# A change to a kernel

A Trainium2 kernel in Tile for eight cores. Each change is traced through the code before it is run; then its result is given, and at the end why.

## The inputs

From the reference program:

~~~python
kernel_name = 'mk_perceiver_d1_seqx_r4_ec94cd'
~~~

The reference program's inputs, by name, type and shape, before any split over the cores:

~~~text
x: bfloat16 [4, 64, 256]
ctx_1024: bfloat16 [4, 1024, 256]
L0_xattn_Wq: bfloat16 [256, 1024]
L0_xattn_Wk: bfloat16 [256, 1024]
L0_xattn_Wv: bfloat16 [256, 1024]
L0_xattn_Wo: bfloat16 [1024, 256]
L0_xattn_bo: bfloat16 [256]
L0_attn_Wq: bfloat16 [256, 256]
L0_attn_Wk: bfloat16 [256, 256]
L0_attn_Wv: bfloat16 [256, 256]
L0_attn_rel_bias_table: bfloat16 [1023, 16]
L0_attn_ln_gamma: bfloat16 [256]
L0_attn_ln_beta: bfloat16 [256]
L0_ffn_Wq: bfloat16 [16, 256, 16]
L0_ffn_Wk: bfloat16 [16, 256, 16]
L0_ffn_Wv: bfloat16 [16, 256, 16]
L0_ffn_gate_W: bfloat16 [256, 8]
L0_ffn_W1: bfloat16 [8, 256, 1024]
L0_ffn_b1: bfloat16 [8, 1024]
L0_ffn_W2: bfloat16 [8, 1024, 256]
L0_ffn_b2: bfloat16 [8, 256]
L0_ffn_ln1_g: bfloat16 [256]
L0_ffn_ln1_b: bfloat16 [256]
L0_ffn_ln2_g: bfloat16 [256]
L0_ffn_ln2_b: bfloat16 [256]
~~~

## The kernel

This version passes the check below.

~~~python
from contextlib import ExitStack
from concourse import mybir
import concourse.bass as bass
from concourse.replica_groups import get_cc_xor_peer_info
BF = mybir.dt.bfloat16
F = mybir.dt.float32
FR = mybir.dt.float32r
ACT = mybir.ActivationFunctionType
OP = mybir.AluOpType
AX = mybir.AxisListType
ET = mybir.EngineType
GROUPS = [list(range(8))]
def input_shard_spec():
    ab = ("core_a", "core_b")
    return {
        "x": (ab, None, None),
        "ctx_1024": (ab, None, None),
        "L0_xattn_Wq": (None, "hbm"),
        "L0_xattn_Wk": (None, "hbm"),
        "L0_xattn_Wv": (None, "hbm"),
        "L0_xattn_Wo": ("hbm", None),
    }
def kernel(tc, ins, outs):
    nc = tc.nc
    V, S, G, T = nc.vector, nc.scalar, nc.gpsimd, nc.tensor
    S.preload_act_table_set("natural_log_exp_and_others")
    with tc.sbuf_pool(name="w", bufs=1) as wp, tc.sbuf_pool(name="a", bufs=1) as ap_, tc.sbuf_pool(name="r", bufs=2) as rp, \
            tc.manual_schedule(engines={ET.PE, ET.Activation, ET.DVE, ET.SP}), ExitStack() as stack:
        def wt(shape, dt, name):
            return wp.tile(shape, dt, name=name)
        def at(shape, dt, name):
            return ap_.tile(shape, dt, name=name)
        def rt(shape, dt, name):
            return rp.tile(shape, dt, name=name)
        peer = at([64, 256], F, "peer")
        ev3 = at([32, 8, 256], BF, "ev3")
        cc = stack.enter_context(tc.collective(replica_groups=GROUPS, shared_outs=[peer[:], ev3[:]], sems=2))
        ld = nc.sync.dma_start
        x_sb = wt([64, 256], BF, "x_sb")
        ld(x_sb[:], ins["x"][0])
        wk = wt([128, 2, 512], BF, "wk")
        ld(wk[:], ins["L0_xattn_Wk"].rearrange("(k p) f -> p k f", p=128))
        wq = wt([128, 2, 512], BF, "wq")
        ld(wq[:], ins["L0_xattn_Wq"].rearrange("(k p) f -> p k f", p=128))
        cv = ins["ctx_1024"][0].rearrange("(t p) d -> p t d", p=128)
        ctx = []
        for q in range(2):
            c_ = wt([128, 4, 256], BF, f"ctx{q}")
            ld(c_[:], cv[:, 4 * q:4 * q + 4])
            ctx.append(c_)
        wv = wt([128, 2, 512], BF, "wv")
        ld(wv[:], ins["L0_xattn_Wv"].rearrange("(k p) f -> p k f", p=128))
        wo = wt([128, 4, 256], BF, "wo")
        ld(wo[:], ins["L0_xattn_Wo"].rearrange("(k p) f -> p k f", p=128))
        def bcast_row(name, nm, n=64):
            t = wt([n, 256], BF, nm)
            ld(t[:], bass.AP(tensor=ins[name], offset=0, ap=[[0, n], [1, 256]]))
            return t
        bo = bcast_row("L0_xattn_bo", "bo")
        waT = []
        for nm in ("q", "k", "v"):
            t = wt([128, 2, 256], BF, "wa" + nm)
            ld(t[:], ins["L0_attn_W" + nm].rearrange("(k p) f -> p k f", p=128))
            waT.append(t)
        brow = wt([64, 64, 16], BF, "brow")
        ld(brow[:].rearrange("p i h -> p (i h)"), bass.AP(tensor=ins["L0_attn_rel_bias_table"], offset=0, ap=[[16, 64], [1, 1024]]))
        ag, ab = bcast_row("L0_attn_ln_gamma", "ag"), bcast_row("L0_attn_ln_beta", "ab")
        wf = []
        for nm in ("q", "k", "v"):
            t = wt([128, 2, 16, 16], BF, "wf" + nm)
            for k in range(2):
                ld(t[:, k], ins["L0_ffn_W" + nm][:, k * 128:(k + 1) * 128, :].rearrange("h p f -> p h f"))
            wf.append(t)
        onesb = wt([128, 512], BF, "onesb")
        V.memset(onesb[:], 1.0)
        ones = wt([128, 128], F, "ones")
        V.memset(ones[:], 1.0)
        eps = wt([128, 1], F, "eps")
        V.memset(eps[:], 1e-5)
        zf = wt([128, 288], F, "zf")
        V.memset(zf[:], 0.0)
        idb = wt([128, 128], BF, "idb")
        G.affine_select(out=idb[:], in_=onesb[:, 0:128], pattern=[[-1, 128]], compare_op=OP.is_equal, fill=0.0, base=0, channel_multiplier=1)
        pv = nc.vector.partition_id()
        par = pv % 2
        ps_ = nc.scalar.partition_id()
        spar = ps_ % 2
        def stats(src, bn=None):
            n = src.shape[0]
            if bn is None:
                bn = rt([64, 6], F, "bn")
                V.bn_stats(bn[0:n], src)
            mv = rt([64, 2], F, "mv")
            V.bn_aggr(mv[0:n], bn[0:n])
            lv = rt([64, 1], F, "lv")
            S.activation(lv[0:n], mv[0:n, 1:2], ACT.Ln, bias=eps[0:n], scale=1.0)
            rs = rt([64, 1], F, "rs")
            S.activation(rs[0:n], lv[0:n], ACT.Exp, scale=-0.5)
            return mv[0:n, 0:1], rs[0:n]
        part = at([64, 256], F, "part")
        xb = at([64, 256], F, "xb")
        QT = [at([128, 2, 128], BF, f"QT{t}") for t in range(4)]
        ctxT = [[at([128, 512], BF, f"ctxT{q}{k}") for k in range(2)] for q in range(2)]
        with tc.psum_pool(name="psS", bufs=2) as pS:
          with tc.psum_pool(name="psU", bufs=4) as pU:
            def ut(shape, dt=F):
                return pU.tile(shape, dt, name="u")
            scr = pS.tile([128, 1024], F, name="s")
            Qp = pS.tile([128, 2, 2, 2, 2, 64], F, name="s")
            def warm(n, w=512):
                for i in range(n):
                    T.matmul(scr[:, 0:w], onesb[:, 0:128], onesb[:, 0:w], start=True, stop=True)
            warm(6)
            wkp = [ut([128, 2, 256], BF) for h in range(2)]
            def wk_tr(h):
                for c in range(2):
                    for k in range(2):
                        T.transpose(wkp[h][:, c, k * 128:(k + 1) * 128], wk[:, k, (2 * h + c) * 128:(2 * h + c + 1) * 128], idb[:])
            wk_tr(0)
            mu, rs = stats(x_sb[:])
            xn = at([64, 256], BF, "xn")
            V.tensor_scalar(xn[:], x_sb[:], mu, rs, op0=OP.subtract, op1=OP.mult)
            xnp = ut([128, 2, 64], BF)
            for k in range(2):
                T.transpose(xnp[:, k], xn[:, k * 128:(k + 1) * 128], idb[0:64, 0:64])
            wk_tr(1)
            wkT = [at([128, 2, 256], BF, f"wkT{h}") for h in range(2)]
            S.copy(wkT[0][:], wkp[0][:])
            xnT = at([128, 2, 64], BF, "xnT")
            V.tensor_copy(xnT[:], xnp[:])
            V.tensor_copy(wkT[1][:], wkp[1][:])
            qp = ut([128, 4, 64])
            for c in range(4):
                for k in range(2):
                    T.matmul(qp[:, c], wq[:, k, c * 128:(c + 1) * 128], xnT[:, k], start=(k == 0), stop=(k == 1))
            qT = at([128, 4, 64], BF, "qT")
            S.activation(qT[:], qp[:], ACT.Copy, scale=0.125)
            ctp = {}
            def qk(t):
                pr, h = t // 2, t % 2
                for c in range(2):
                    for k in range(2):
                        T.matmul(Qp[:, pr, h, k, c], wkT[h][64 * pr:64 * pr + 64, c, k * 128:(k + 1) * 128], qT[64 * pr:64 * pr + 64, 2 * h + c], start=True, stop=True)
            def qev(t, eng):
                eng(QT[t][:], Qp[:, t // 2, t % 2].rearrange("p k c i -> p k (c i)"))
            def ctx_tr(q, k):
                ctp[q, k] = ut([128, 4, 128], BF)
                for t in range(4):
                    T.transpose(ctp[q, k][:, t], ctx[q][:, t, k * 128:(k + 1) * 128], idb[:])
            def ctx_ev(q, k, eng):
                eng(ctxT[q][k][:], ctp[q, k][:].rearrange("p a b -> p (a b)"))
            ctx_tr(0, 0)
            ctx_tr(0, 1)
            for t in range(4):
                qk(t)
            ctx_tr(1, 0)
            ctx_tr(1, 1)
            ctx_ev(0, 0, V.tensor_copy)
            ctx_ev(0, 1, S.copy)
            qev(0, V.tensor_copy)
            ctx_ev(1, 0, V.tensor_copy)
            ctx_ev(1, 1, S.copy)
            qev(2, V.tensor_copy)
            qev(3, V.tensor_copy)
            qev(1, S.copy)
          with tc.psum_pool(name="psT", bufs=2) as pT, tc.psum_pool(name="psM", bufs=1) as pM:
            sps, P, sm, Pn, PTp, PT = {}, {}, {}, {}, {}, {}
            def sim(t, q):
                if q == 0:
                    sps[t] = pS.tile([128, 1024], F, name="s")
                for k in range(2):
                    T.matmul(sps[t][:, q * 512:(q + 1) * 512], QT[t][:, k], ctxT[q][k][:], start=(k == 0), stop=(k == 1))
            nms = {}
            def mxe(t, exp=True):
                nm = rt([128, 1], F, "nm")
                if t == 0:
                    nm2 = rt([128, 2], F, "nm2")
                    for q in range(2):
                        V.tensor_reduce(nm2[:, q:q + 1], sps[t][:, q * 512:(q + 1) * 512], axis=AX.X, op=OP.max, negate=True)
                    V.tensor_tensor(nm[:], nm2[:, 0:1], nm2[:, 1:2], op=OP.min)
                else:
                    V.tensor_reduce(nm[:], sps[t][:], axis=AX.X, op=OP.max, negate=True)
                nms[t] = nm
                if exp:
                    expo(t)
            def expo(t):
                P[t] = rt([128, 1024], BF, "P")
                sm[t] = rt([128, 1], F, "sm")
                S.activation(P[t][:], sps[t][:], ACT.Exp, bias=nms[t][:], scale=1.0, accum_out=sm[t][:])
            def norm(t):
                ri = rt([128, 1], F, "ri")
                V.reciprocal(ri[:], sm[t][:])
                Pn[t] = rt([128, 1024], BF, "Pn")
                V.tensor_scalar(Pn[t][:], P[t][:], ri[:], None, op0=OP.mult)
            def tr(t):
                PTp[t] = [pT.tile([128, 4, 128], BF, name="t") for q in range(2)]
                for j in range(8):
                    T.transpose(PTp[t][j // 4][:, j % 4], Pn[t][:, j * 128:(j + 1) * 128], idb[:])
                PT[t] = [rt([128, 4, 128], BF, f"PT{q}") for q in range(2)]
            def pev(t, q, eng):
                eng(PT[t][q][:], PTp[t][q][:])
            ZT = [at([128, 2, 128], BF, f"ZT{t}") for t in range(3)]
            zps = {}
            def zmm(t):
                zps[t] = pM.tile([128, 2, 128], F, name=f"m{t % 2}")
                for j in range(8):
                    for k in range(2):
                        T.matmul(zps[t][:, k], ctx[j // 4][:, j % 4, k * 128:(k + 1) * 128], PT[t][j // 4][:, j % 4], start=(j == 0 and k == 0), stop=(j == 7), skip_group_check=True)
            oT = [at([128, 2, 64], BF, f"oT{h}") for h in range(2)]
            ops = {}
            def out(pr, h, z):
                for c in range(2):
                    hd = 2 * (2 * h + c) + pr
                    for k in range(2):
                        T.matmul(ops[0][64 * pr:64 * pr + 64, h, c], wv[:, k, hd * 64:(hd + 1) * 64], z(k)[:, c * 64:c * 64 + 64], start=(k == 0), stop=(k == 1))
            sim(0, 0)
            sim(0, 1)
            sim(1, 0)
            sim(1, 1)
            WAps, WA = {}, {}
            def wa_tr(i, pool, name):
                WAps[i] = pool.tile([128, 2, 256], BF, name=name)
                for k in range(2):
                    for e in range(2):
                        T.transpose(WAps[i][:, k, e * 128:(e + 1) * 128], waT[i][:, e, k * 128:(k + 1) * 128], idb[:])
            def wa_ev(i):
                w = wt([128, 2, 256], BF, f"WA{i}")
                (S.copy if i == 2 else V.tensor_copy)(w[:], WAps[i][:])
                WA[i] = w[:]
            wa_tr(0, pM, "m0")
            wa_tr(1, pM, "m1")
            mxe(0)
            mxe(1)
            norm(0)
            sim(2, 0)
            sim(2, 1)
            tr(0)
            wa_ev(0)
            wa_ev(1)
            norm(1)
            pev(0, 0, S.copy)
            pev(0, 1, S.copy)
            sim(3, 0)
            sim(3, 1)
            mxe(2)
            tr(1)
            mxe(3, exp=False)
            pev(1, 1, S.copy)
            expo(3)
            norm(2)
            pev(1, 0, V.tensor_copy)
            zmm(0)
            S.copy(ZT[0][:], zps[0][:])
            tr(2)
            zmm(1)
            pev(2, 0, V.tensor_copy)
            pev(2, 1, S.copy)
            norm(3)
            tr(3)
            S.copy(ZT[1][:], zps[1][:])
            zmm(2)
            pev(3, 0, V.tensor_copy)
            pev(3, 1, S.copy)
            ops[0] = pS.tile([128, 2, 2, 64], F, name="s")
            z3 = [pM.tile([128, 128], F, name="m1"), pS.tile([128, 128], F, name="s")]
            ZT3 = [at([128, 128], BF, f"ZT3{k}") for k in range(2)]
            for k in range(2):
                for j in range(8):
                    T.matmul(z3[k][:], ctx[j // 4][:, j % 4, k * 128:(k + 1) * 128], PT[3][j // 4][:, j % 4], start=(j == 0), stop=(j == 7))
                if k == 0:
                    S.copy(ZT[2][:], zps[2][:])
                    out(0, 0, lambda k: ZT[0][:, k])
                    out(0, 1, lambda k: ZT[1][:, k])
                    out(1, 0, lambda k: ZT[2][:, k])
                    S.copy(ZT3[0][:], z3[0][:])
            V.tensor_copy(ZT3[1][:], z3[1][:])
            S.copy(oT[0][:], ops[0][:, 0])
            S.copy(oT[1][0:64], ops[0][0:64, 1])
            out(1, 1, lambda k: ZT3[k][:])
            yp = pM.tile([64, 256], F, name="m0")
            for c in range(2):
                T.matmul(yp[:], oT[0][:, c], wo[:, c], start=(c == 0), stop=False)
            V.tensor_copy(oT[1][64:128], ops[0][64:128, 1])
            for c in range(2):
                T.matmul(yp[:], oT[1][:, c], wo[:, 2 + c], start=False, stop=(c == 1))
            G.tensor_tensor(xb[:], x_sb[:], bo[:], op=OP.add)
            G.tensor_scalar(xb[:], xb[:], 0.5, None, op0=OP.mult)
            V.tensor_tensor(part[:], yp[:], xb[:], op=OP.add)
        for arm in tc.SwitchCoreId([ET.Pool]):
            p = get_cc_xor_peer_info(arm.logical, 1, node_id_4=arm.node_id_4)
            cc.remote_dma(peer[:], part[:], remote_sem=cc.sems[0], pid=p.peer_pid, routing_id=p.peer_routing_id, dma_engine_mask=p.peer_dma_mask)
        cc.wait_inc(cc.sems[0], 16, acquire=[peer[:]])
        W1 = [wt([128, 2, 1024], BF, f"W1_{e}") for e in range(8)]
        W2 = [wt([128, 8, 256], BF, f"W2_{e}") for e in range(8)]
        def ldW1(e):
            ld(W1[e][:], ins["L0_ffn_W1"][e].rearrange("(k p) f -> p k f", p=128))
        def ldW2(e):
            ld(W2[e][:], ins["L0_ffn_W2"][e].rearrange("(k p) f -> p k f", p=128))
        gate = wt([128, 2, 8], BF, "gate")
        ld(gate[:], ins["L0_ffn_gate_W"].rearrange("(k p) e -> p k e", p=128))
        g1, b1r = bcast_row("L0_ffn_ln1_g", "g1", 32), bcast_row("L0_ffn_ln1_b", "b1r", 32)
        g2, b2r = bcast_row("L0_ffn_ln2_g", "g2", 32), bcast_row("L0_ffn_ln2_b", "b2r", 32)
        eb1 = wt([16, 4, 128], BF, "eb1")
        ld(eb1[:], ins["L0_ffn_b1"].rearrange("(a b) (t p) -> (b t) a p", b=2, p=128))
        eb2 = wt([8, 256], BF, "eb2")
        ld(eb2[:], ins["L0_ffn_b2"][:, :])
        for e in range(2):
            ldW1(e)
        gdum = wt([1, 4], F, "gdum")
        ld(gdum[:], part[0:1, 0:4])
        for e in range(2, 8):
            ldW1(e)
        for e in range(8):
            ldW2(e)
        def asel(out, in_, pattern, base, cm, op=OP.is_equal, fill=0.0):
            G.affine_select(out=out, in_=in_, pattern=pattern, compare_op=op, fill=fill, base=base, channel_multiplier=cm)
        idf = wt([128, 128], F, "idf")
        asel(idf[:], ones[:], [[-1, 128]], 0, 1)
        idr = wt([128, 128], FR, "idr")
        G.tensor_copy(idr[:], idf[:])
        m4 = wt([128, 4], F, "m4")
        G.memset(m4[:], 0.0)
        for b in range(2):
            asel(m4[64 * b:64 * b + 64], ones[64 * b:64 * b + 64, 0:4], [[-16, 4]], 0, 1, op=OP.is_ge)
            asel(m4[64 * b:64 * b + 64], m4[64 * b:64 * b + 64], [[16, 4]], 15, -1, op=OP.is_ge)
        qzB, qzC, vblks = [], [], []
        for e in range(2):
            t = wt([128, 2, 64], FR, f"qzB{e}")
            G.tensor_copy(t[:].rearrange("p a b -> p (a b)"), zf[:, 0:128])
            qzB.append(t)
            t = wt([128, 4, 32], FR, f"qzC{e}")
            G.tensor_copy(t[:].rearrange("p a b -> p (a b)"), zf[:, 0:128])
            qzC.append(t)
        for st_ in range(2):
            vb = wt([128, 8, 2, 18], FR, f"vblk{st_}")
            G.tensor_copy(vb[:].rearrange("p a b c -> p (a b c)"), zf[:])
            for b in range(2):
                G.tensor_copy(vb[64 * b:64 * b + 64, :, b, 16:18], ones[64 * b:64 * b + 64, 0:16].rearrange("p (a b) -> p a b", a=8))
            vblks.append(vb)
        Bfr = wt([128, 8, 64], FR, "Bfr")
        arev = wt([64, 2, 64], BF, "arev")
        asel(arev[:], onesb[0:64, 0:128].rearrange("p (a b) -> p a b", a=2), [[0, 2], [1, 64]], -63, 1)
        WF = [t[:].rearrange("p k h f -> p k (h f)") for t in wf]
        negm2 = wt([128, 96], BF, "negm2")
        G.memset(negm2[:], 0.0)
        for b in range(4):
            asel(negm2[32 * b:32 * b + 32], negm2[32 * b:32 * b + 32], [[-1, 96]], 32, 1, op=OP.is_ge, fill=-1e30)
        sel16 = wt([16, 16, 32], BF, "sel16")
        asel(sel16[:], onesb[0:16].rearrange("p (a b) -> p a b", a=16), [[-1, 16], [0, 32]], 0, 1)
        sel2 = wt([8, 8, 32], BF, "sel2")
        asel(sel2[:], onesb[0:8, 0:256].rearrange("p (a b) -> p a b", a=8), [[-1, 8], [0, 32]], 0, 1)
        istk = wt([128, 32], FR, "istk")
        bm = wt([128, 4], F, "bm")
        for b in range(4):
            asel(istk[32 * b:32 * b + 32], ones[32 * b:32 * b + 32, 0:32], [[-1, 32]], 0, 1)
        asel(bm[:], ones[:, 0:4], [[-32, 4]], 0, 1, op=OP.is_ge)
        asel(bm[:], bm[:], [[32, 4]], 31, -1, op=OP.is_ge)
        pW = stack.enter_context(tc.psum_pool(name="psW", bufs=1))
        with tc.psum_pool(name="psB", bufs=7) as pB:
            def pt(shape, dt=F):
                return pB.tile(shape, dt, name="b")
            scr = pW.tile([128, 512], F, name="scr")
            def warm(n, w=512):
                for i in range(n):
                    T.matmul(scr[:, 0:w], onesb[:, 0:128], onesb[:, 0:w], start=True, stop=True)
            wa_tr(2, pB, "b")
            wa_ev(2)
            Bps = []
            for q in range(2):
                ps = pt([128, 32, 16])
                T.matmul(ps[:].rearrange("p i h -> p (i h)"), arev[:].rearrange("p a b -> p (a b)"), brow[:, 32 * q:32 * q + 32].rearrange("p i h -> p (i h)"), start=True, stop=True)
                Bps.append(ps)
            warm(6)
            def b_ev(q):
                for b in range(2):
                    S.copy(Bfr[64 * b:64 * b + 64, :, 32 * q:32 * q + 32], Bps[q][64 * b:64 * b + 64].rearrange("p i (a b) -> p a b i", b=2)[:, :, b])
            x1 = at([64, 256], F, "x1")
            V.tensor_tensor(x1[:], part[:], peer[:], op=OP.add)
            def project(src, W, qz, own, vblk):
                ps = pt([128, 2, 64], FR)
                for k in range(2):
                    T.transpose(ps[:, k], src[:, k * 128:(k + 1) * 128], idr[0:64, 0:64])
                xh = rt([128, 2, 64], BF, "xh")
                V.tensor_copy(xh[:], ps[:])
                xl = rt([128, 2, 64], BF, "xl")
                V.tensor_tensor(xl[:], ps[:], xh[:], op=OP.subtract)
                kqt = [pt([128, 2, 64]) for w in range(2)]
                kq = [[kqt[w][:, e] for w in range(2)] for e in range(2)]
                for x_ in (xh, xl):
                    for w in (1, 0):
                        for e in range(2):
                            for k in range(2):
                                T.matmul(kq[e][w], W[w][:, k, e * 128:(e + 1) * 128], x_[:, k], start=(k == 0 and e == 0 and x_ is xh), stop=(k == 1 and x_ is xl), skip_group_check=True)
                kxs = []
                for e in range(2):
                    kx = rt([128, 4, 64], FR, f"kx{e}")
                    V.tensor_tensor(kx[:], kq[e][1].unsqueeze(1).broadcast_to([128, 4, 64]), m4[:].unsqueeze(2).broadcast_to([128, 4, 64]), op=OP.mult)
                    kxs.append(kx)
                    for s in range(2):
                        if own:
                            S.copy(qz[e][64 * s:64 * s + 64, 2 * e + s], kq[e][0][64 * s:64 * s + 64, bass.ds(32 * spar, 32)])
                        else:
                            S.copy(qz[e][64 * s:64 * s + 64, s], kq[e][0][64 * s:64 * s + 64])
                vp = pt([128, 256])
                def vmm(lo):
                    x_ = xl if lo else xh
                    for k in range(2):
                        for b in range(2):
                            T.matmul(vp[64 * b:64 * b + 64], x_[:, k], W[2][:, k], start=(k == 0 and not lo), stop=(k == 1 and lo), skip_group_check=True)
                def vev():
                    vv = vp[:].rearrange("p (a b f) -> p a b f", a=8, b=2)
                    for b in range(2):
                        S.copy(vblk[64 * b:64 * b + 64, :, b, 0:16], vv[64 * b:64 * b + 64, :, b, :])
                return kxs, vmm, vev
            def softmax_un(sp, n):
                m = rt([128, n], FR, "mx")
                V.tensor_reduce(m[:], sp[:], axis=AX.X, op=OP.max, negate=True)
                T.matmul(sp[:], idr[:], m[:].unsqueeze(2).broadcast_to([128, n, 64]), start=False, stop=True, skip_group_check=True)
                pe = rt([128, n * 64], FR, "pe")
                S.activation(pe[:], sp[:].rearrange("p a b -> p (a b)"), ACT.Exp, scale=0.0625)
                return pe
            def ln_apply(os_, n, gam, res, out, bn=None):
                mu, rs = stats(os_, bn)
                tmp = rt([64, 256], F, "lt")
                V.scalar_tensor_tensor(tmp[0:n], os_, mu, gam, op0=OP.subtract, op1=OP.mult)
                V.scalar_tensor_tensor(out, tmp[0:n], rs, res, op0=OP.mult, op1=OP.add)
            mu, rs = stats(x1[:])
            b_ev(0)
            b_ev(1)
            xn1 = at([64, 256], FR, "xn1")
            V.tensor_scalar(xn1[:], x1[:], mu, rs, op0=OP.subtract, op1=OP.mult)
            negm = wt([128, 64], BF, "negm")
            selp = wt([64, 32], FR, "selp")
            V.tensor_copy(negm[:], negm2[:, bass.ds(32 - 32 * par, 64)])
            V.tensor_copy(selp[:], idf[0:64, bass.ds(32 * par, 32)])
            x1b = at([64, 256], F, "x1b")
            G.tensor_tensor(x1b[:], x1[:], ab[:], op=OP.add)
            vblk = vblks[0]
            kxs, vmm, vev = project(xn1, WA, qzB, False, vblk)
            vmm(False)
            sp = []
            for e in range(2):
                p = pt([128, 4, 64])
                T.matmul(p[:].rearrange("p a b -> p (a b)"), qzB[e][:].rearrange("p a b -> p (a b)"), kxs[e][:].rearrange("p a b -> p (a b)"), start=True, stop=True, skip_group_check=True)
                sp.append(p)
            vmm(True)
            pes = [softmax_un(sp[e], 4) for e in range(2)]
            vev()
            os_ = at([64, 256], F, "osB")
            os3 = os_[:].rearrange("p (a b) -> p a b", a=16)
            bn2 = at([64, 2, 6], F, "bn2")
            pTs = []
            for e in range(2):
                tp = pt([128, 2, 128], FR)
                for c in range(2):
                    T.transpose(tp[:, c], pes[e][:, c * 128:(c + 1) * 128], idr[:])
                pT_ = rt([128, 2, 128], FR, "pT")
                (V.tensor_copy if e == 0 else S.copy)(pT_[:], tp[:])
                pTs.append(pT_)
            os_l = []
            for e in range(2):
                o = pt([64, 4, 2, 18])
                for s in range(2):
                    for c in range(2):
                        a = 2 * s + c
                        T.matmul(o[:, a].rearrange("p b f -> p (b f)"), pTs[e][:, c, s * 64:(s + 1) * 64], vblk[:, 4 * e + a].rearrange("p b f -> p (b f)"), start=True, stop=True)
                os_l.append(o[:].rearrange("p a b f -> p (a b) f"))
            ob = pt([64, 8, 2, 18])
            for a in range(8):
                T.matmul(ob[:, a].rearrange("p b f -> p (b f)"), Bfr[:, a], vblk[:, a].rearrange("p b f -> p (b f)"), start=True, stop=True)
            ob16 = ob[:].rearrange("p a b f -> p (a b) f")
            for e in range(2):
                ri = rt([64, 8], F, "riB")
                V.reciprocal(ri[:], os_l[e][:, :, 16])
                V.tensor_tensor(os3[:, 8 * e:8 * e + 8], os_l[e][:, :, 0:16], ri[:].unsqueeze(2).broadcast_to([64, 8, 16]), op=OP.mult)
            for e in range(2):
                V.tensor_tensor(os3[:, 8 * e:8 * e + 8], os3[:, 8 * e:8 * e + 8], ob16[:, 8 * e:8 * e + 8, 0:16], op=OP.add)
            for e in range(2):
                V.bn_stats(bn2[:, e], os_[:, 128 * e:128 * e + 128])
            warm(6)
            x2 = at([64, 256], F, "x2")
            ln_apply(os_[:], 64, ag[:], x1b[:], x2[:], bn2)
            mu, rs = stats(x2[:])
            xr = [at([64, 256], FR, f"xr{i}") for i in range(2)]
            n2 = xr[1]
            V.tensor_scalar(n2[:], x2[:], mu, rs, op0=OP.subtract, op1=OP.mult)
            G.tensor_copy(xr[0][:], x2[:])
        with tc.psum_pool(name="psC", bufs=5) as pB, tc.psum_pool(name="psH", bufs=1) as pH:
            def pt(shape, dt=F):
                return pB.tile(shape, dt, name="b")
            hps = [pH.tile([128, 2, 8, 32], F, name=f"h{i}") for i in range(2)]
            def hbias(i):
                T.matmul(hps[i][:].rearrange("p a b c -> p (a b c)"), eb1[:, i], sel16[:].rearrange("p a b -> p (a b)"), start=True, stop=False, skip_group_check=True)
            hbias(0)
            hbias(1)
            vblk = vblks[1]
            sp = pt([128, 4, 64])
            spf = sp[:].rearrange("p a b -> p (a b)")
            T.matmul(sp[:], idb[:], negm[:].unsqueeze(1).broadcast_to([128, 4, 64]), start=True, stop=False)
            warm(5)
            kxs, vmm, vev = project(n2, WF, qzC, True, vblk)
            vmm(False)
            for e in range(2):
                T.matmul(spf, qzC[e][:].rearrange("p a b -> p (a b)"), kxs[e][:].rearrange("p a b -> p (a b)"), start=False, stop=(e == 1))
            vmm(True)
            vev()
            pe = softmax_un(sp, 4)
            own = pt([32, 2, 256])
            for i in range(2):
                T.matmul(own[:, i], selp[:], xr[i][:], start=True, stop=True)
            owns = at([32, 2, 256], F, "owns")
            S.copy(owns[:], own[:])
            n2b = at([32, 256], F, "n2b")
            G.tensor_tensor(n2b[:], owns[:, 1], b1r[:], op=OP.add)
            xb2 = at([32, 256], F, "xb2")
            G.tensor_tensor(xb2[:], owns[:, 0], b2r[:], op=OP.add)
            o = pt([32, 8, 2, 18])
            tp = [pt([128, 128], FR) for c in range(2)]
            for c in range(2):
                T.transpose(tp[c][:], pe[:, c * 128:(c + 1) * 128], idr[:])
            pTs = [rt([128, 128], FR, f"pTc{c}") for c in range(2)]
            V.tensor_copy(pTs[0][:], tp[0][:])
            S.copy(pTs[1][:], tp[1][:])
            for c in range(2):
                for es in range(4):
                    a = 2 * es + c
                    T.matmul(o[:, a].rearrange("p b f -> p (b f)"), pTs[c][:, es * 32:(es + 1) * 32], vblk[:, a].rearrange("p b f -> p (b f)"), start=True, stop=True)
            o16 = o[:].rearrange("p a b f -> p (a b) f")
            os_ = at([32, 256], F, "osC")
            ri = at([32, 16], F, "riC")
            V.reciprocal(ri[:], o16[:, :, 16])
            V.tensor_tensor(os_[:].rearrange("p (a b) -> p a b", a=16), o16[:, :, 0:16], ri[:].unsqueeze(2).broadcast_to([32, 16, 16]), op=OP.mult)
            y = at([32, 256], F, "y")
            ln_apply(os_[:], 32, g1[:], n2b[:], y[:])
            xy = at([32, 256], F, "xy")
            G.tensor_tensor(xy[:], xb2[:], y[:], op=OP.add)
            o2 = [pt([128, 256]) for g in range(2)]
            for g in range(2):
                T.matmul(o2[g][:], sel2[:, 4 * g:4 * g + 4].rearrange("p a b -> p (a b)"), eb2[:], start=True, stop=False, skip_group_check=True)
            hps += [pt([128, 2, 8, 32]) for i in range(2)]
            hbias(2)
            hbias(3)
            warm(4)
            yps = pt([128, 2, 32])
            for k in range(2):
                T.transpose(yps[:, k], y[:, k * 128:(k + 1) * 128], idf[0:32, 0:32])
            yT0 = at([128, 2, 32], BF, "yT0")
            V.tensor_copy(yT0[:], yps[:])
            yT = at([128, 2, 4, 32], BF, "yT")
            V.tensor_copy(yT[:], yT0[:].unsqueeze(2).broadcast_to([128, 2, 4, 32]))
            yTl = at([128, 2, 4, 32], BF, "yTl")
            V.tensor_tensor(yTl[:], yps[:].unsqueeze(2).broadcast_to([128, 2, 4, 32]), yT[:], op=OP.subtract)
            def gemm1(e):
                for t in range(8):
                    for k in range(2):
                        T.matmul(hps[e // 2][:, e % 2, t], W1[e][:, k, t * 128:(t + 1) * 128], yT0[:, k], start=False, stop=(k == 1 and t == 7 and e % 2 == 1), skip_group_check=True)
            hs = [at([128, 2, 8, 32], BF, f"hs{i}") for i in range(4)]
            def relu(i):
                if i % 2 == 0:
                    S.activation(hs[i][:], hps[i][:], ACT.Relu)
                else:
                    V.tensor_scalar(hs[i][:], hps[i][:], 0.0, None, op0=OP.max)
            def gemm2(g):
                for t in range(8):
                    for c in range(4):
                        e = 4 * g + c
                        T.matmul(o2[g][32 * c:32 * c + 32], hs[e // 2][:, e % 2, t], W2[e][:, t], start=False, stop=(t == 7), skip_group_check=True)
            gemm1(0)
            gemm1(1)
            lg = pt([128, 8])
            for y_ in (yT, yTl):
                for k in range(2):
                    T.matmul(lg[:], y_[:, k].rearrange("p a b -> p (a b)"), gate[:, k], start=(k == 0 and y_ is yT), stop=(k == 1 and y_ is yTl))
            for e in range(2, 8):
                gemm1(e)
            m8 = at([128, 8], F, "m8")
            ls = at([128, 8], F, "ls")
            V.tensor_copy(ls[:], lg[:])
            V.max(m8[:], ls[:])
            nm1 = at([128, 1], F, "nm1")
            V.tensor_scalar(nm1[:], m8[:, 0:1], -1.0, None, op0=OP.mult)
            ex = at([128, 8], F, "ex")
            S.activation(ex[:], ls[:], ACT.Exp, bias=nm1[:], scale=1.0)
            relu(0)
            wx = at([128, 2, 4], F, "wx")
            den = at([128, 1], F, "den")
            V.scalar_tensor_tensor(wx[:].rearrange("p a b -> p (a b)"), ls[:], m8[:, 1:2], ex[:], op0=OP.is_ge, op1=OP.mult, accum_out=den[:])
            relu(1)
            gemm2(0)
            rd = at([128, 1], F, "rd")
            V.reciprocal(rd[:], den[:])
            wm = at([128, 2, 4], F, "wm")
            V.tensor_tensor(wm[:], wx[:], bm[:].unsqueeze(1).broadcast_to([128, 2, 4]), op=OP.mult)
            wr = at([128, 2], F, "wr")
            V.tensor_reduce(wr[:], wm[:], axis=AX.X, op=OP.add)
            w2 = at([128, 2], F, "w2")
            V.tensor_scalar(w2[:], wr[:], rd[:], None, op0=OP.mult)
            relu(2)
            relu(3)
            gemm2(1)
            os2 = [at([128, 256], FR, f"os2{g}") for g in range(2)]
            S.activation(os2[0][:], o2[0][:], ACT.Identity, scale=w2[:, 0:1])
            V.tensor_scalar(os2[1][:], o2[1][:], w2[:, 1:2], None, op0=OP.mult)
            fp = pt([32, 256])
            for g in range(2):
                T.matmul(fp[:], istk[:], os2[g][:], start=(g == 0), stop=(g == 1))
            fo = at([32, 256], BF, "fo")
            ln_apply(fp[:], 32, g2[:], xy[:], fo[:])
            inc = cc.remote_dma_broadcast_einops(ev3[:], fo[:], remote_sem=cc.sems[1], repeat="R p f -> S p R f")
            cc.wait_inc(cc.sems[1], inc, acquire=[ev3[:]])
            ld(outs[0].rearrange("b (u t) d -> t b u d", u=2), ev3[:].rearrange("p (b u) f -> p b u f", u=2))
~~~

## The check

Each version is built for the chip and then run in the instruction-level simulator with its race detector on. The run must end, and the outputs must be finite and agree with the reference within bounds. A version can fail by a data race, a semaphore race, a deadlock, NaN or inf, wrong values, a read of memory that it has not written, or a refusal by the build. The simulator fills memory that was never written with NaN and refuses most reads of bytes that still belong to an earlier tile. Tile gives a tile its slot at its first write; tiles of one tag take their slots in the order in which the code first writes them, while other ready work may be reordered; a deadlock over slots is found when the kernel is built.

## Change 1, to the kernel above

~~~diff
--- before.py
+++ after.py
@@ -38,16 +38,18 @@
         ld = nc.sync.dma_start
         x_sb = wt([64, 256], BF, "x_sb")
         ld(x_sb[:], ins["x"][0])
-        wk = wt([128, 2, 512], BF, "wk")
-        ld(wk[:], ins["L0_xattn_Wk"].rearrange("(k p) f -> p k f", p=128))
-        wq = wt([128, 2, 512], BF, "wq")
-        ld(wq[:], ins["L0_xattn_Wq"].rearrange("(k p) f -> p k f", p=128))
+        wkv = ins["L0_xattn_Wk"].rearrange("(k p) f -> p k f", p=128)
+        wqv = ins["L0_xattn_Wq"].rearrange("(k p) f -> p k f", p=128)
+        wk = [wt([128, 2, 256], BF, f"wk{h}") for h in range(2)]
+        wq = [wt([128, 2, 256], BF, f"wq{h}") for h in range(2)]
         cv = ins["ctx_1024"][0].rearrange("(t p) d -> p t d", p=128)
-        ctx = []
+        ctx = [wt([128, 4, 256], BF, f"ctx{q}") for q in range(2)]
+        ld(wk[0][:], wkv[:, :, 0:256])
+        ld(wq[0][:], wqv[:, :, 0:256])
         for q in range(2):
-            c_ = wt([128, 4, 256], BF, f"ctx{q}")
-            ld(c_[:], cv[:, 4 * q:4 * q + 4])
-            ctx.append(c_)
+            ld(ctx[q][:], cv[:, 4 * q:4 * q + 4])
+        ld(wk[1][:], wkv[:, :, 256:512])
+        ld(wq[1][:], wqv[:, :, 256:512])
         wv = wt([128, 2, 512], BF, "wv")
         ld(wv[:], ins["L0_xattn_Wv"].rearrange("(k p) f -> p k f", p=128))
         wo = wt([128, 4, 256], BF, "wo")
@@ -106,16 +108,43 @@
             def ut(shape, dt=F):
                 return pU.tile(shape, dt, name="u")
             scr = pS.tile([128, 1024], F, name="s")
-            Qp = pS.tile([128, 2, 2, 2, 2, 64], F, name="s")
             def warm(n, w=512):
                 for i in range(n):
                     T.matmul(scr[:, 0:w], onesb[:, 0:128], onesb[:, 0:w], start=True, stop=True)
-            warm(6)
-            wkp = [ut([128, 2, 256], BF) for h in range(2)]
+            sps, P, sm, Pn, PTp, PT, nms = {}, {}, {}, {}, {}, {}, {}
+            wkT = [at([128, 2, 256], BF, f"wkT{h}") for h in range(2)]
+            qT = [at([128, 2, 64], BF, f"qT{h}") for h in range(2)]
+            wkp, qp, Qp, ctp = {}, {}, {}, {}
             def wk_tr(h):
+                wkp[h] = ut([128, 2, 256], BF)
                 for c in range(2):
                     for k in range(2):
-                        T.transpose(wkp[h][:, c, k * 128:(k + 1) * 128], wk[:, k, (2 * h + c) * 128:(2 * h + c + 1) * 128], idb[:])
+                        T.transpose(wkp[h][:, c, k * 128:(k + 1) * 128], wk[h][:, k, c * 128:(c + 1) * 128], idb[:])
+            def qmm(h):
+                qp[h] = ut([128, 2, 64])
+                for c in range(2):
+                    for k in range(2):
+                        T.matmul(qp[h][:, c], wq[h][:, k, c * 128:(c + 1) * 128], xnT[:, k], start=(k == 0), stop=(k == 1))
+            def qk(h):
+                Qp[h] = ut([128, 2, 2, 2, 64])
+                for pr in range(2):
+                    for c in range(2):
+                        for k in range(2):
+                            T.matmul(Qp[h][:, pr, k, c], wkT[h][64 * pr:64 * pr + 64, c, k * 128:(k + 1) * 128], qT[h][64 * pr:64 * pr + 64, c], start=True, stop=True)
+            def qev(pr, h, eng):
+                eng(QT[2 * pr + h][:], Qp[h][:, pr].rearrange("p k c i -> p k (c i)"))
+            def ctx_tr(q, k):
+                ctp[q, k] = ut([128, 4, 128], BF)
+                for t in range(4):
+                    T.transpose(ctp[q, k][:, t], ctx[q][:, t, k * 128:(k + 1) * 128], idb[:])
+            def ctx_ev(q, k, eng):
+                eng(ctxT[q][k][:], ctp[q, k][:].rearrange("p a b -> p (a b)"))
+            def sim(t, q):
+                if q == 0:
+                    sps[t] = pS.tile([128, 1024], F, name="s")
+                for k in range(2):
+                    T.matmul(sps[t][:, q * 512:(q + 1) * 512], QT[t][:, k], ctxT[q][k][:], start=(k == 0), stop=(k == 1))
+            warm(5)
             wk_tr(0)
             mu, rs = stats(x_sb[:])
             xn = at([64, 256], BF, "xn")
@@ -123,54 +152,34 @@
             xnp = ut([128, 2, 64], BF)
             for k in range(2):
                 T.transpose(xnp[:, k], xn[:, k * 128:(k + 1) * 128], idb[0:64, 0:64])
-            wk_tr(1)
-            wkT = [at([128, 2, 256], BF, f"wkT{h}") for h in range(2)]
             S.copy(wkT[0][:], wkp[0][:])
             xnT = at([128, 2, 64], BF, "xnT")
             V.tensor_copy(xnT[:], xnp[:])
-            V.tensor_copy(wkT[1][:], wkp[1][:])
-            qp = ut([128, 4, 64])
-            for c in range(4):
-                for k in range(2):
-                    T.matmul(qp[:, c], wq[:, k, c * 128:(c + 1) * 128], xnT[:, k], start=(k == 0), stop=(k == 1))
-            qT = at([128, 4, 64], BF, "qT")
-            S.activation(qT[:], qp[:], ACT.Copy, scale=0.125)
-            ctp = {}
-            def qk(t):
-                pr, h = t // 2, t % 2
-                for c in range(2):
-                    for k in range(2):
-                        T.matmul(Qp[:, pr, h, k, c], wkT[h][64 * pr:64 * pr + 64, c, k * 128:(k + 1) * 128], qT[64 * pr:64 * pr + 64, 2 * h + c], start=True, stop=True)
-            def qev(t, eng):
-                eng(QT[t][:], Qp[:, t // 2, t % 2].rearrange("p k c i -> p k (c i)"))
-            def ctx_tr(q, k):
-                ctp[q, k] = ut([128, 4, 128], BF)
-                for t in range(4):
-                    T.transpose(ctp[q, k][:, t], ctx[q][:, t, k * 128:(k + 1) * 128], idb[:])
-            def ctx_ev(q, k, eng):
-                eng(ctxT[q][k][:], ctp[q, k][:].rearrange("p a b -> p (a b)"))
+            qmm(0)
+            S.activation(qT[0][:], qp[0][:], ACT.Copy, scale=0.125)
             ctx_tr(0, 0)
+            ctx_ev(0, 0, V.tensor_copy)
+            qk(0)
             ctx_tr(0, 1)
-            for t in range(4):
-                qk(t)
+            qev(0, 0, V.tensor_copy)
+            ctx_ev(0, 1, S.copy)
             ctx_tr(1, 0)
             ctx_tr(1, 1)
-            ctx_ev(0, 0, V.tensor_copy)
-            ctx_ev(0, 1, S.copy)
-            qev(0, V.tensor_copy)
             ctx_ev(1, 0, V.tensor_copy)
             ctx_ev(1, 1, S.copy)
-            qev(2, V.tensor_copy)
-            qev(3, V.tensor_copy)
-            qev(1, S.copy)
+            qev(1, 0, V.tensor_copy)
+            sim(0, 0)
+            sim(0, 1)
+            wk_tr(1)
+            S.copy(wkT[1][:], wkp[1][:])
+            sim(2, 0)
+            sim(2, 1)
+            qmm(1)
+            S.activation(qT[1][:], qp[1][:], ACT.Copy, scale=0.125)
+            qk(1)
+            qev(0, 1, S.copy)
+            qev(1, 1, S.copy)
           with tc.psum_pool(name="psT", bufs=2) as pT, tc.psum_pool(name="psM", bufs=1) as pM:
-            sps, P, sm, Pn, PTp, PT = {}, {}, {}, {}, {}, {}
-            def sim(t, q):
-                if q == 0:
-                    sps[t] = pS.tile([128, 1024], F, name="s")
-                for k in range(2):
-                    T.matmul(sps[t][:, q * 512:(q + 1) * 512], QT[t][:, k], ctxT[q][k][:], start=(k == 0), stop=(k == 1))
-            nms = {}
             def mxe(t, exp=True):
                 nm = rt([128, 1], F, "nm")
                 if t == 0:
@@ -202,7 +211,7 @@
             ZT = [at([128, 2, 128], BF, f"ZT{t}") for t in range(3)]
             zps = {}
             def zmm(t):
-                zps[t] = pM.tile([128, 2, 128], F, name=f"m{t % 2}")
+                zps[t] = pM.tile([128, 2, 128], F, name=f"m{(0, 0, 1, 1)[t]}")
                 for j in range(8):
                     for k in range(2):
                         T.matmul(zps[t][:, k], ctx[j // 4][:, j % 4, k * 128:(k + 1) * 128], PT[t][j // 4][:, j % 4], start=(j == 0 and k == 0), stop=(j == 7), skip_group_check=True)
@@ -213,10 +222,6 @@
                     hd = 2 * (2 * h + c) + pr
                     for k in range(2):
                         T.matmul(ops[0][64 * pr:64 * pr + 64, h, c], wv[:, k, hd * 64:(hd + 1) * 64], z(k)[:, c * 64:c * 64 + 64], start=(k == 0), stop=(k == 1))
-            sim(0, 0)
-            sim(0, 1)
-            sim(1, 0)
-            sim(1, 1)
             WAps, WA = {}, {}
             def wa_tr(i, pool, name):
                 WAps[i] = pool.tile([128, 2, 256], BF, name=name)
@@ -230,35 +235,35 @@
             wa_tr(0, pM, "m0")
             wa_tr(1, pM, "m1")
             mxe(0)
-            mxe(1)
+            mxe(2)
             norm(0)
-            sim(2, 0)
-            sim(2, 1)
+            sim(1, 0)
+            sim(1, 1)
             tr(0)
             wa_ev(0)
             wa_ev(1)
-            norm(1)
+            norm(2)
             pev(0, 0, S.copy)
             pev(0, 1, S.copy)
             sim(3, 0)
             sim(3, 1)
-            mxe(2)
-            tr(1)
+            mxe(1)
+            tr(2)
             mxe(3, exp=False)
-            pev(1, 1, S.copy)
+            pev(2, 1, S.copy)
             expo(3)
-            norm(2)
-            pev(1, 0, V.tensor_copy)
+            norm(1)
+            pev(2, 0, V.tensor_copy)
             zmm(0)
             S.copy(ZT[0][:], zps[0][:])
-            tr(2)
-            zmm(1)
-            pev(2, 0, V.tensor_copy)
-            pev(2, 1, S.copy)
+            tr(1)
+            zmm(2)
+            pev(1, 0, V.tensor_copy)
+            pev(1, 1, S.copy)
             norm(3)
             tr(3)
-            S.copy(ZT[1][:], zps[1][:])
-            zmm(2)
+            S.copy(ZT[2][:], zps[2][:])
+            zmm(1)
             pev(3, 0, V.tensor_copy)
             pev(3, 1, S.copy)
             ops[0] = pS.tile([128, 2, 2, 64], F, name="s")
@@ -268,7 +273,7 @@
                 for j in range(8):
                     T.matmul(z3[k][:], ctx[j // 4][:, j % 4, k * 128:(k + 1) * 128], PT[3][j // 4][:, j % 4], start=(j == 0), stop=(j == 7))
                 if k == 0:
-                    S.copy(ZT[2][:], zps[2][:])
+                    S.copy(ZT[1][:], zps[1][:])
                     out(0, 0, lambda k: ZT[0][:, k])
                     out(0, 1, lambda k: ZT[1][:, k])
                     out(1, 0, lambda k: ZT[2][:, k])
~~~

### Trace

1. The hunks in order.
 - Loads: `wk` and `wq` become two half tiles each, `[128, 2, 256]` BF, loaded around the two `ctx` loads.
 - Helpers: `Qp` leaves `pS`. `qmm(h)`, `qk(h)`, `qev(pr, h, eng)`, `ctx_tr` and `sim` now sit inside the `pU` block. `Qp[h]` is a `"u"` tile `[128, 2, 2, 2, 64]` F. `qT` becomes two tiles. `warm(6)` becomes `warm(5)`.
 - Body: head half 0 runs first, then `sim(0)`, `wk_tr(1)`, `sim(2)`, `qmm(1)`, `qk(1)` and two `S.copy` evacuations.
 - `zmm` takes tags m0, m0, m1, m1 for t = 0..3.
 - The softmax pipeline goes in the order 0, 2, 1, 3, and the ZT copies are swapped to match.

2. Loads. `wkv[:, :, 0:256]` into `wk[0]` gives `[128, 2, 256]` on both sides. `wk_tr(h)` reads `wk[h][:, k, c * 128:(c + 1) * 128]`, which is old column `(2h + c) * 128`. `qmm(h)` reads `wq[h]` with the same mapping. Each name is written by its own `ld` before its first read. Total SBUF bytes for these are unchanged.

3. Could the `"u"` slots (bufs=4) deadlock? First writes in order: wkp0, xnp, qp0, ctp00, Qp0, ctp01, ctp10, ctp11, wkp1, qp1, Qp1.
 - Qp0 (5th) needs wkp0 freed by `S.copy(wkT[0]...)`; ctp01 needs xnp freed by the `xnT` copy; ctp10 needs qp0 freed by the `qT[0]` activation.
 - ctp11 needs ctp00 freed by `ctx_ev(0, 0, ...)`; wkp1 needs a slot freed by an earlier evacuation.
 - qp1 and Qp1 need slots freed by earlier evacuations.
 
 Every release precedes its claimant in the code and depends only on earlier TensorE work, so there is no cycle.

4. `pS` (two slots of two banks): scr, sps0, sps2, sps1, sps3, ops0, z3[1]. sps2 takes scr's slot, which has no reader. sps1 waits for `expo(0)`, sps3 for `expo(2)`, ops0 for `expo(1)` and z3[1] for `expo(3)`. In ScalarE order, `expo(0)`, `expo(2)`, `pev(0, ...)`, `expo(1)`, `pev(2, 1)`, `expo(3)` each depend on TensorE work issued earlier. PSUM totals 4 + 4 banks, then 4 + 2 + 2.

5. Do the rotated tags of `rp` hold?
 - P1 needs `norm(0)`; P3 needs `norm(2)`, issued on VectorE before `mxe(1)`.
 - Pn1 needs `tr(0)`; Pn3 needs `tr(2)`.
 - PT1 needs `zmm(0)`; PT3 needs `zmm(2)`, which is ahead of `tr(3)` on TensorE.
 - PTp for `tr(1)` needs `pev(2, 1)` and `pev(2, 0)`; the latter follows `norm(1)`, which needs `expo(1)`, earlier.
 
 These close.

6. `pM`: zps0 takes m0 after `wa_ev(0)`, zps2 takes m1 after `wa_ev(1)`, zps1 takes m0 after the ZT0 copy, z3[0] takes m1 after the ZT2 copy, and yp takes m0 after the ZT1 copy. `out(0, 1)` uses ZT1 and `out(1, 0)` uses ZT2, which agrees with t = 2·pr + h. The values are right.

7. Now `qk(h)`: `T.matmul(Qp[h][:, pr, k, c], wkT[h][64 * pr:64 * pr + 64, c, ...], qT[h][64 * pr:64 * pr + 64, c], start=True, stop=True)`. Operands for pr = 0 start at partition 0 with K = 64, and for pr = 1 at partition 64 with K = 64. The Trainium skill's tensor-engine page says the row position comes from where the operands start in SBUF, and that matmuls on distinct row groups run concurrently. So pr = 0 and pr = 1 are different row tiles, rows 0-63 and rows 64-127.

8. Which banks do they write? Old `Qp` was `[128, 2, 2, 2, 2, 64]` indexed `[:, pr, h, k, c]`: pr has a stride of 2·2·2·64 = 512 fp32 = 2 KiB, so pr = 0 lay in one bank and pr = 1 in the other. New `Qp[h]` is `[128, 2, 2, 2, 64]` indexed `[:, pr, k, c]`: pr has a stride of 2·2·64 = 256 fp32 = 1 KiB, and the whole tile is 512 fp32 = 2 KiB, a single bank. Bytes 0-1023 belong to pr = 0 and bytes 1024-2047 to pr = 1. All 128 partitions (M = 128) are written, so the four quadrants are shared.

9. Does anything order the two? For h = 0, the trips are pr = 0 (c, k) = (0,0), (0,1), (1,0), (1,1), then pr = 1 in the same four. The fourth writes fp32 columns 192-255 of the bank from rows 0-63; the fifth writes columns 256-319 from rows 64-127. Both read `wkT[0]` and `qT[0]`, each evacuated by one whole-tile copy, so the fifth has no new semaphore to wait on. Between them lies no other instruction on TensorE.

 Queue order is all that remains. The Trainium skill's PSUM page says different row tiles may not access one bank at the same time, that software must synchronise them, and that such writes raise a collision at 4 or more fp32 columns per matmul. Here N is 64. Tile adds no wait between two TensorE writes to one tile, which is safe except across row tiles of one bank. Nothing closes this.

10. Could disjoint columns or `start=True` save it? The collision is by bank and quadrant, not address, so disjoint columns do not. The clearing of bits by `start=True` is harmless, since each output is one matmul, but that concerns values and not concurrency. `qk(1)` repeats the pattern on Qp1.

 As a comparison, `out` uses K = 128 with two column tiles, so rows are common. `hbias` (rows 0-15) against `gemm1` (all rows) overlaps in rows and therefore cannot run side by side. `qk` alone has disjoint row tiles in one bank.

11. Forecast: slots, tags, shapes and indices all close. The unordered pair is the last pr = 0 and first pr = 1 matmul of `qk(0)`, two row tiles writing one PSUM bank, present on every schedule because TensorE keeps the code's order. It is met early, before any output. A PSUM bank conflict is expected to be reported as the first failure.

Verdict before the run: it fails with a data race (chance of passing: 10 in 100).

### Result

The version failed with a data race.

~~~text
concourse.bass_interp.WorkerRaceCondition: Worker process crashed during simulation: 1 (exit code 1), 2 (exit code 1), 3 (exit code 1), 4 (exit code 1), 5 (exit code 1), 6 (exit code 1), 7 (exit code 1), 8 (exit code 1)
Worker 1 raised bass_rust.PsumBankConflict: PSUM bank conflict (core 0): PE WRITE(u_225) and the earlier PE WRITE(u_225) both use PSUM bank 7, partitions 0-31, and nothing orders them: the earlier instruction is PE instruction #46 and engine PE is only synchronized with PE instructions through #30. PSUM collision: two Tensor Engine matmuls from different row tiles (stationary operands at SBUF partitions 0 and 64, tiling mode 64x128) write the same PSUM bank quadrant (partitions 0-127 and 0-127) without ordering. The PE array runs different row tiles of one tiling mode concurrently; on trn2 thi [cut]
Prior Instruction I-229 :  PE Matmult out=[dt.float32@u_225_set+192:[[512, 128], [1, 64]]] in=[dt.bfloat16@qT0_185_set+64:[[128, 64], [1, 64]], dt.bfloat16@wkT0_183_set+384:[[512, 64], [1, 128]]] start_tensor_calc=True stop_tensor_calc=True tile_size=(64, 128) tile_position=(0, 0) ldweights=False  layer=timed_kernel
Current Instruction I-230 :  PE Matmult out=[dt.float32@u_225_set+256:[[512, 128], [1, 64]]] in=[dt.bfloat16@qT0_185_set+8192:[[128, 64], [1, 64]], dt.bfloat16@wkT0_183_set+32768:[[512, 64], [1, 128]]] start_tensor_calc=True stop_tensor_calc=True tile_size=(64, 128) tile_position=(64, 0) ldweights=False  layer=timed_kernel
Prior Instruction Traceback:
File "kernel.py", line 162, in kernel
qk(0)
File "kernel.py", line 133, in qk
T.matmul(Qp[h][:, pr, k, c], wkT[h][64 * pr:64 * pr + 64, c, k * 128:(k + 1) * 128], qT[h][64 * pr:64 * pr + 64, c], start=True, stop=True)
~~~

## Trying a fix

Steps 7 to 9 found this fault. Instructions I-229 and I-230 are the fourth and fifth matmuls of `qk(0)`: columns 192 and 256 of `u_225`, tile positions (0, 0) and (64, 0), both in bank 7. `qk(1)` repeats it, so each pair needs its own bank.

~~~diff
--- before.py
+++ after.py
@@ -127,11 +127,11 @@
                         T.matmul(qp[h][:, c], wq[h][:, k, c * 128:(c + 1) * 128], xnT[:, k], start=(k == 0), stop=(k == 1))
             def qk(h):
-                Qp[h] = ut([128, 2, 2, 2, 64])
                 for pr in range(2):
+                    Qp[pr, h] = ut([128, 2, 2, 64])
                     for c in range(2):
                         for k in range(2):
-                            T.matmul(Qp[h][:, pr, k, c], wkT[h][64 * pr:64 * pr + 64, c, k * 128:(k + 1) * 128], qT[h][64 * pr:64 * pr + 64, c], start=True, stop=True)
+                            T.matmul(Qp[pr, h][:, k, c], wkT[h][64 * pr:64 * pr + 64, c, k * 128:(k + 1) * 128], qT[h][64 * pr:64 * pr + 64, c], start=True, stop=True)
             def qev(pr, h, eng):
-                eng(QT[2 * pr + h][:], Qp[h][:, pr].rearrange("p k c i -> p k (c i)"))
+                eng(QT[2 * pr + h][:], Qp[pr, h][:].rearrange("p k c i -> p k (c i)"))
             def ctx_tr(q, k):
                 ctp[q, k] = ut([128, 4, 128], BF)
~~~

Each row tile now writes its own live PSUM tile, hence its own bank, in both calls of `qk`. The `u` sequence grows from 11 to 13 tiles over the same 4 slots. The closest claim is `ctp[1, 1]` after `qev(0, 0, ...)`; every release still stands before its claimant in the code. PSUM stays at 8 banks. A fault hidden later in the reordered softmax remains the chief risk. Chance of passing: 91 in 100.

The patched version passed the check.

The run confirms that separate banks cure the fault in both `qk` calls, and that slots, tags and values of the reordered softmax pass as well; the patched version was not run on a chip. A bank for each `(pr, h)` is more than the rule asks: only the two `pr` of one unordered run of matmuls must lie in different banks, and the old `Qp` kept both `h` of one `pr` in one bank. Nothing of the change is undone. The cost is 13 `u` tiles instead of 11 over 4 slots: `ctp[1, 1]`, for one, now waits for `qev(0, 0, ...)` rather than `ctx_ev(0, 0, ...)`.

## Why change 1 failed

The deciding rule is in the Trainium skill's PSUM page: different row tiles may not write one bank at once, and software must order them. Before the change, `Qp[:, pr, h, k, c]` gave each `pr`, and so each row tile, a bank of its own. A chip would be harmed: that page reports error 1004 for such writes at 4 or more fp32 columns per matmul.

The trace in hindsight. The forecast was right, and by the real cause. Steps 7 to 9 decided it: row tiles, then the 1 KiB `pr` stride, then the absence of a wait between the fourth and fifth matmuls.

Step 10 holds as well: only `qk` takes operands that start at SBUF partition 64, while those of every other matmul and transpose in the kernel start at partition 0, so no other pair has disjoint row tiles. Step 4's wait of ops0 for `expo(1)` recounts correctly: `pS` runs scr, sps0, sps2, sps1, sps3, ops0, z3[1].

The first result confirms step 9. The version was built and reached the simulator, so the build found no deadlock over the slots of steps 3 to 6. Its run stopped before the softmax code; the patched version ran through that code and passed, which bears out steps 5 and 6.

To carry over. When a PSUM tile is reshaped or split, recompute the byte stride of each index that also selects the operands' start partition: if two row tiles of one tiling mode then fall in one 2 KiB bank and quadrant, TensorE queue order does not protect them.
